# A change to a kernel

A Trainium2 kernel in raw Bass. Each change is traced through the code before it is run; then its result is given, and at the end why.

## The inputs

From the reference program:

~~~python
kernel_name = 'mk_decoder_preln_d4_seqx_r8_0bc415'
~~~

The reference program's inputs, by name, type and shape:

~~~text
x: float32 [8, 56, 128]
ctx_1024: float32 [8, 1500, 128]
mask_BxS2_ik0: int32 [8, 1500]
L0_attn_in_proj_w: float32 [384, 128]
L0_attn_in_proj_b: float32 [384]
L0_attn_out_w: float32 [128, 128]
L0_attn_out_b: float32 [128]
L0_attn_lin1_w: float32 [512, 128]
L0_attn_lin1_b: float32 [512]
L0_attn_lin2_w: float32 [128, 512]
L0_attn_lin2_b: float32 [128]
L0_attn_ln1_g: float32 [128]
L0_attn_ln1_b: float32 [128]
L0_attn_ln2_g: float32 [128]
L0_attn_ln2_b: float32 [128]
L0_xattn_Wq: float32 [128, 128]
L0_xattn_Wkv: float32 [256, 128]
L0_xattn_Wout: float32 [128, 128]
L0_ffn_ln_g: float32 [128]
L0_ffn_ln_b: float32 [128]
L0_ffn_Wq: float32 [128, 1024]
L0_ffn_Wk: float32 [128, 1024]
L0_ffn_Wv: float32 [128, 1024]
L0_ffn_q_scale: float32 [16, 1, 64]
L0_ffn_k_scale: float32 [16, 1, 64]
L0_ffn_Wo: float32 [1024, 128]
L0_ffn_gate_w: float32 [128, 8]
L0_ffn_gate_b: float32 [8]
L0_ffn_w1: float32 [8, 128, 512]
L0_ffn_b1: float32 [8, 512]
L0_ffn_w2: float32 [8, 512, 128]
L0_ffn_b2: float32 [8, 128]
L1_attn_norm1_w: float32 [128]
L1_attn_Wq: float32 [128, 128]
L1_attn_Wk: float32 [128, 128]
L1_attn_Wv: float32 [128, 128]
L1_attn_beta_w: float32 [128, 1]
L1_attn_beta_b: float32 [1]
L1_attn_Wo: float32 [128, 128]
L1_attn_alpha_logit: float32 [128]
L1_attn_norm2_w: float32 [128]
L1_attn_w_gate: float32 [128, 256]
L1_attn_w_up: float32 [128, 256]
L1_attn_w_down: float32 [256, 128]
L1_ffn_Wg: float32 [128, 8]
L1_ffn_W1: float32 [8, 128, 512]
L1_ffn_b1: float32 [8, 512]
L1_ffn_W2: float32 [8, 512, 128]
L1_ffn_b2: float32 [8, 128]
L2_attn_w_norm: float32 [128]
L2_attn_W_in: float32 [512, 128]
L2_attn_W_dt: float32 [256, 256]
L2_attn_b_dt: float32 [256]
L2_attn_W_out: float32 [128, 256]
L2_xattn_q_w: float32 [128, 128]
L2_xattn_q_b: float32 [128]
L2_xattn_k_w: float32 [128, 128]
L2_xattn_k_b: float32 [128]
L2_xattn_v_w: float32 [128, 128]
L2_xattn_v_b: float32 [128]
L2_ffn_weight: float32 [128, 128]
L3_attn_time_decay: float32 [64]
L3_attn_time_first: float32 [64]
L3_attn_W_key: float32 [64, 128]
L3_attn_W_value: float32 [64, 128]
L3_attn_W_output: float32 [128, 64]
L3_attn_W_shift: float32 [128, 128]
L3_attn_shift_gate: float32 [128]
L3_attn_ln_w: float32 [128]
L3_attn_ln_b: float32 [128]
L3_xattn_Wq: float32 [128, 128]
L3_xattn_bq: float32 [128]
L3_xattn_Wk: float32 [128, 128]
L3_xattn_bk: float32 [128]
L3_xattn_Wv: float32 [128, 128]
L3_xattn_bv: float32 [128]
L3_xattn_Wo: float32 [128, 128]
L3_xattn_bo: float32 [128]
L3_ffn_router: float32 [128, 8]
L3_ffn_experts_gate: float32 [8, 128, 64]
L3_ffn_experts_up: float32 [8, 128, 64]
L3_ffn_experts_down: float32 [8, 64, 128]
L3_ffn_shared_gate: float32 [128, 128]
L3_ffn_shared_up: float32 [128, 128]
L3_ffn_shared_down: float32 [128, 128]
~~~

## The kernel

This version passes the check below. Parts that the changes do not touch are left out, as marked.

~~~python
import concourse.bass as bass
from concourse import mybir
from contextlib import ExitStack
import math
import numpy as np
B, S, D = 8, 56, 128
T = B * S
SK = 1500
KP, KJ = 125, 12
E, F = 8, 512
FC = F // 128
TT, NT = 112, 4
# ... lines 13 to 52 left out
BIG0 = [("wq", 1024), ("wk", 1024), ("wv", 1024), ("wo", 1024), ("w1", E * F), ("w2", E * F)]
NBIG = sum(n for _, n in BIG0)
XL = [
    dict(name="l0x", hd=16, G=4, R=32, K1=128, K2=128, halves=1, rope=True, scale=0.25, valid=0),
    dict(name="l2x", hd=8, G=8, R=16, K1=65, K2=97, halves=2, rope=False, scale=1 / math.sqrt(8), valid=1),
    dict(name="l3x", hd=8, G=8, R=16, K1=65, K2=97, halves=2, rope=False, scale=8 ** -0.5, valid=2),
# ... lines 59 to 63 left out
    two = cfg["halves"] == 2
# ... lines 65 to 81 left out
        self.per = per
    def at(self, L, b, k=0):
# ... lines 84 to 98 left out
def build(nc, small, big0, big1, ctx, mrow, mcol, rope, out, scratch):
# ... lines 100 to 104 left out
    with es:
# ... lines 106 to 108 left out
        def sem(name):
            if name not in made:
                made[name] = es.enter_context(nc.semaphore(name))
            return made[name]
# ... lines 113 to 121 left out
        def wb(name, a, n):
            return WB[:, BAT[name] + a:BAT[name] + a + n]
        X = w("x")
        IDN = w("ident")
        Y = sb("Y", [128, T])
        Z = sb("Z", [128, T])
# ... lines 128 to 130 left out
        KS = sb("KS", [128, 2, 12000 + 288], f16)
        KS32 = KS[:, :, :].rearrange("p a n -> p (a n)").bitcast(f32)
        R = sb("R", [128, 2 * KJ * D + 2 * SK + SK])
        CT = R[0:KP, 0:2 * KJ * D].rearrange("p (a j d) -> p a j d", a=2, j=KJ)
        KHL = R[:, 2 * KJ * D:2 * KJ * D + 2 * SK].bitcast(f16).rearrange(
            "p (a h n) -> p a h n", a=2, h=2)
        CTH = R[:, 2 * KJ * D + 2 * SK:].bitcast(f16).rearrange("p (h n) -> p h n", h=2)
# ... lines 138 to 155 left out
        PS = es.enter_context(nc.psum_tensor("PS", [128, 8, 512], f32))
# ... lines 157 to 160 left out
        def bank(n, cols=T, p=128):
            return PS[0:p, n, 0:cols]
# ... lines 163 to 176 left out
        V, A, G, PE = nc.vector, nc.scalar, nc.gpsimd, nc.tensor
        def mm(out_, l, r, start=True, stop=True, skip=False):
            return PE.matmul(out_, l, r, start=start, stop=stop, skip_group_check=skip)
# ... lines 180 to 194 left out
        def norm_act(act, name, src, eps, ready=None):
# ... lines 196 to 207 left out
            for h in range(2):
                act.wait_ge(sem("act_chain"), logs[h])
                A.activation(half(RS, h), half(RS, h), ACT.Exp, scale=-0.5).then_inc(sem("rstd_ready"), 1)
# ... lines 211 to 234 left out
        q0, k0, v0 = R[:, 0:T], R[:, T:2 * T], R[0:S, 2 * T:2 * T + 1024]
        QB = R[:, 1920:1920 + 1792].rearrange("p (a n) -> p a n", a=2)
        SM = R[:, 3712:3712 + 1792].rearrange("p (a n) -> p a n", a=2)
        VN = Z[0:S, 0:256].rearrange("p (a n) -> p a n", a=2)
        OG = R[0:S, 1920:1920 + 1024]
        H4 = R[:, 0:4 * T].rearrange("p (f t) -> p f t", f=FC)
        M16 = OM[0:S, 0, 0, 0:16]
        D16 = OM[0:S, 0, 0, 16:32]
        def l0a_pe(pe):
# ... lines 244 to 271 left out
            for b in range(B):
                last = PE.transpose(PS[:, 4, b * S:(b + 1) * S], OG[:, b * 128:(b + 1) * 128], IDN[0:S, 0:S])
            last.then_inc(sem("l0a_ot"), 1)
            pe.wait_ge(sem("l0a_a"), 1)
            mm(bank(5), w("l0a_out"), R[:, 4000:4000 + T]).then_inc(sem("l0a_o"), 1)
# ... lines 277 to 285 left out
        def l0a_act(act):
# ... lines 287 to 290 left out
            A.activation(v0.rearrange("p (a n) -> p a n", a=2), PS[0:S, 4:6, :], ACT.Copy).then_inc(sem("l0a_kv"), 1)
            for b in range(B):
                act.wait_ge(sem("l0a_less"), b + 1)
                A.activation(SM[0:S, b % 2, :], SM[0:S, b % 2, :], ACT.Exp).then_inc(sem("l0a_exp"), 1)
# ... lines 295 to 310 left out
        MROW = KS32[0:8, 0:SK].bitcast(i32)
        R16 = KS[0:8, 1, 0:2 * SK].rearrange("p (v k) -> p v k", v=2)
        KT32 = VA[:, 0, 0:2 * B * KJ].bitcast(i32)
        def masks_dve(dve):
            V.tensor_copy(IDH[:, :], IDN)
# ... lines 316 to 322 left out
        def l0a_dve(dve):
# ... lines 324 to 351 left out
            V.tensor_scalar(R[:, 4000:4000 + T], bank(4), 1 / math.sqrt(S), None, ALU.mult).then_inc(sem("l0a_a"), 1)
# ... lines 353 to 380 left out
        CTX = R[:, 0:2 * SK].bitcast(f16).rearrange("p (a h k) -> p a h k", a=2, h=2)
# ... lines 382 to 418 left out
        def x_sp(sp, L):
# ... lines 420 to 425 left out
            def stack_k(i, u, b, half):
# ... lines 427 to 429 left out
                for n in range(4):
                    sp.dma_start(ks(cfg, u)[cfg["R"] * n:cfg["R"] * (n + 1), g0:g0 + gs, :],
                                 kscr[u, :, n % 2, :].rearrange("(g p) n -> p g n", p=cfg["R"])[:, g0:g0 + gs, :]
# ... lines 433 to 436 left out
            def step(i, u, b, has_d, has_c, has_b):
# ... lines 438 to 450 left out
                if has_c:
# ... lines 452 to 454 left out
                    for h in range(2):
                        for n in range(4):
                            r0 = cfg["R"] * n + cfg["hd"] * h
# ... lines 458 to 493 left out
        def x_pe(pe, L, ahead=False):
# ... lines 495 to 506 left out
            def step(i, u, b, has_d, has_c, has_b):
# ... lines 508 to 516 left out
                def short(kind, c):
# ... lines 518 to 530 left out
                    elif kind == "T":
                        if c == 0:
                            pe.wait_ge(sem(f"ctx_in{u2}"), dma_at(L, i2, C_DMAS))
                        for k in range(4):
                            last = PE.transpose(PS[:, n, k * KP:(k + 1) * KP], CT[:, u2, 4 * c + k, :], IDN[0:KP, 0:KP])
                        last.then_inc(sem("t_ready"), 1)
                        before[n] = [(sem("t_copied"), THREE.at(L, b + 2, c + 1))]
                    elif kind in "KR":
# ... lines 539 to 548 left out
                        done = 2 * c + (kind == "R") + 1 if cfg["rope"] else c + 1
# ... lines 550 to 623 left out
        def x_act(act, L, ahead=False):
# ... lines 625 to 629 left out
            def step(i, u, b, has_d, has_c, has_b):
                i1, u1 = later(i, u, 1)
                i2, u2 = later(i, u, 2)
                for scores, maxima, other in slots(cfg):
                    if has_d:
                        for m in scores:
                            act.wait_ge(sem("s_ready"), UNITS.at(L, b, m + 1 + CLEAR))
                            act.wait_ge(sem("p_ready"), UNITS.at(L, b, m - 3 + 4))
                            A.activation(PH[:, m % 4, :, 0:S],
                                         PS[0:KP, score_bank(m), 0:T].rearrange("p (h t) -> p h t", h=8), ACT.Exp)
                            act.wait_ge(*low_done(L, b, m - 2))
                            A.activation(PR[m % 2][0:KP, :], PS[0:KP, score_bank(m), 0:T], ACT.Exp
                                         ).then_inc(sem("e_ready"), 1)
                    for kind, c in other:
                        if kind == "V" and has_c:
                            act.wait_ge(sem("v_ready"), THREE.at(L, b + 1, c + 1))
                            v, high, low = v_halves(cfg, banks[kind, c], u1, c)
                            A.activation(high, v, ACT.Copy).then_inc(sem("v_high"), 1)
                        if kind == "T" and has_b:
# ... lines 649 to 652 left out
                            A.activation(CTH[:, 0, c * 500:(c + 1) * 500], PS[:, banks[kind, c], 0:500], ACT.Copy
# ... lines 654 to 660 left out
                        if kind == "G" and has_b:
                            act.wait_ge(sem("g_ready"), ONE.at(L, b + 3))
                            A.activation(GC[:, one(b + 2), :], PS[:, one(banks[kind, c]), 0:128], ACT.Copy
                                         ).then_inc(sem("g_copied"), 1)
                        if kind == "SH" and has_c:
                            act.wait_ge(sem("sh_ready"), SHIFTS.at(L, b + 1, c + 1))
                            row = SR[96:97, u1, :] if cfg["rope"] else QS[96:97, u1, c * 512:(c + 1) * 512]
                            A.activation(row, PS[96:97, banks[kind, c], :], ACT.Copy).then_inc(sem("sh_copied"), 1)
# ... lines 669 to 673 left out
        def x_dve(dve, L, ahead=False):
# ... lines 675 to 694 left out
            def step(i, u, b, has_d, has_c, has_b):
                i1, u1 = later(i, u, 1)
                i2, u2 = later(i, u, 2)
                for scores, maxima, other in slots(cfg):
# ... lines 699 to 707 left out
                    for kind, c in other:
# ... lines 709 to 726 left out
                        if kind in "KR" and has_b:
                            src = PS[:, banks[kind, c], 0:500]
                            if cfg["rope"]:
                                r = int(kind == "R")
# ... lines 731 to 777 left out
        def x_pool(pool, L):
            cfg = XL[L]
            if L == 1:
                pool.wait_ge(*x_is(6))
                for u in range(2):
                    link(pool, "pool_chain", G.memset(KS32[64:128, u * 6144:u * 6144 + 4 * SK], 0.0))
                    link(pool, "pool_chain", G.memset(KS32[96:97, u * 6144:u * 6144 + 4 * SK], ONE_ONE))
# ... lines 785 to 812 left out
        def l0x_end_pe(pe):
            pe.wait_ge(sem("f_copied"), folds(0, B + 1))
            mm(bank(2), w("l0x_out"), AO[:, 1:, :]).then_inc(sem("x_out"), 1)
        def l0x_end_dve(dve):
            dve.wait_ge(sem("x_out"), 1)
            V.tensor_tensor(X, X, bank(2), ALU.add).then_inc(sem("x_ready"), 1)
        CF = sb("CF", [8, T])
        HR = KS32[:, 4096:4096 + 3 * T].rearrange("p (a t) -> p a t", a=3)
        TK = sb("TK", [TT, 12, NT, 8])
        TI = sb("TI", [TT, NT, 8], u32)
        TS = sb("TS", [TT, 8, NT])
        ROUTER_AT = {"l0f": 1, "l1f": 2, "l3f": 3}
        MOE_AT = {"l0f": 0, "l1f": 1}
        def moe_pe(pe, nm, hin):
            pe.wait_ge(sem("router_cf"), ROUTER_AT[nm])
            def coefficients(e):
                if e >= 2:
                    pe.wait_ge(sem("moe_hg"), (MOE_AT[nm] * E + e - 1) * FC)
                mm(bank(e % 2), bc(w("ident", e, 1, 8), 8, 128), CF[:, :]).then_inc(sem("moe_bc"), 1)
            def down(m):
                pe.wait_ge(sem("moe_hg"), MOE_AT[nm] * E * FC + m + 1)
                mm(bank(6), wb("w2", m * 128, 128), HR[:, m % 3, :], m == 0, False).then_inc(sem("moe_dn"), 1)
            for m in range(E * FC):
                if m % FC == 0:
                    coefficients(m // FC)
                if m >= 4:
                    pe.wait_ge(sem("moe_hid"), MOE_AT[nm] * E * FC + m - 3)
                mm(bank(2 + m % 4), wb("w1", m * 128, 128), hin).then_inc(sem("moe_up"), 1)
                if m >= 2:
                    down(m - 2)
            down(E * FC - 2)
            down(E * FC - 1)
            mm(bank(6), w(nm + "_b2", 0, 128, 8), CF[:, :], False, True).then_inc(sem("moe_sum"), 1)
        def moe_act(act, nm, func):
            for m in range(E * FC):
                act.wait_ge(sem("moe_up"), MOE_AT[nm] * E * FC + m + 1)
                if m >= 3:
                    act.wait_ge(sem("moe_dn"), MOE_AT[nm] * E * FC + m - 2)
                A.activation(HR[:, m % 3, :], bank(2 + m % 4), func, bias=w(nm + "_b1", m, 1)
                             ).then_inc(sem("moe_hid"), 1)
        def moe_dve(dve, nm):
            for m in range(E * FC):
                if m % FC == 0:
                    dve.wait_ge(sem("moe_bc"), MOE_AT[nm] * E + m // FC + 1)
                dve.wait_ge(sem("moe_hid"), MOE_AT[nm] * E * FC + m + 1)
                V.tensor_tensor(HR[:, m % 3, :], HR[:, m % 3, :], bank(m // FC % 2), ALU.mult
                                ).then_inc(sem("moe_hg"), 1)
        def router_pe(pe, nm, hin, weights, bias=None):
            for j in range(NT):
                dst = PS[0:TT, 7, j * 8:(j + 1) * 8]
                last = mm(dst, hin[:, j * TT:(j + 1) * TT], w(weights), True, bias is None)
                if bias is not None:
                    last = mm(dst, w("ones", 0, TT, 1), w(bias, 0, 8, 1), False, True)
            last.then_inc(sem("router_logits"), 1)
        def to_experts_pe(pe, nm, mats):
            pe.wait_ge(sem("router_route"), ROUTER_AT[nm])
            for k, n in enumerate(mats):
                for j in range(NT):
                    last = PE.transpose(PS[0:8, 2 + k, j * TT:(j + 1) * TT], TK[:, n, j, :], IDN[0:TT, 0:TT])
            last.then_inc(sem("router_byexp"), 1)
        def col(k):
            return bc(TS[:, k, :].unsqueeze(2), TT, NT, 8)
        def softmax_dve(dve, nm, top=False):
            dve.wait_ge(sem("router_logits"), ROUTER_AT[nm])
            link(dve, "dve_chain", V.tensor_copy(TK[:, 0], PS[0:TT, 7, 0:32].rearrange("p (j e) -> p j e", j=NT)))
            link(dve, "dve_chain", V.tensor_reduce(TS[:, 0, :], TK[:, 0], AX.X, ALU.max))
            V.tensor_tensor(TK[:, 1], TK[:, 0], col(0), ALU.subtract).then_inc(sem("router_gless"), 1)
            if top:
                for j in range(NT):
                    link(dve, "dve_chain", V.max(TK[:, 4, j, :], TK[:, 0, j, :]))
                    link(dve, "dve_chain", V.max_index(TI[:, j, :], TK[:, 4, j, :], TK[:, 0, j, :]))
                link(dve, "dve_chain", V.tensor_copy(TK[:, 5], TI[:, :, :]))
                for k in range(2):
                    link(dve, "dve_chain", V.tensor_tensor(
                        TK[:, 2 + k], bc(w("iota", p=TT).unsqueeze(1), TT, NT, 8),
                        bc(TK[:, 5, :, k:k + 1], TT, NT, 8), ALU.is_equal))
            dve.wait_ge(sem("router_gexp"), ROUTER_AT[nm])
            link(dve, "dve_chain", V.tensor_reduce(TS[:, 1, :], TK[:, 1], AX.X, ALU.add))
            link(dve, "dve_chain", V.reciprocal(TS[:, 1, :], TS[:, 1, :]))
        def softmax_act(act, nm):
# ... lines 893 to 905 stand in the diff
            normed(pe, "l0f_1")
            pe.wait_ge(sem("big0_in"), 96)
            def squares(m):
                pe.wait_ge(sem("l0f_sq"), m + 1)
                if m >= 2:
                    pe.wait_ge(sem("l0f_rs"), m - 1)
                mm(bank(4 + m % 2), w("half"), RQ[:, m % 4, :]).then_inc(sem("l0f_ss"), 1)
            for m in range(16):
                if m >= 4:
                    pe.wait_ge(sem("l0f_qk"), m - 3)
                mm(bank(RAW[m % 4]), wb("wq", m * 128, 128), Z[:, :]).then_inc(sem("l0f_raw"), 1)
                if m >= 2:
                    squares(m - 2)
            squares(14)
# ... lines 920 to 929 stand in the diff
                if b >= 2:
                    pe.wait_ge(sem("l0f_sb"), b - 1)
                for g in range(8):
                    for h in range(2):
                        last = mm(PS[64 * h:64 * h + 64, 2 + b % 2, g * S:(g + 1) * S],
                                  QK[64 * h:64 * h + 64, g, b, :], QK[64 * h:64 * h + 64, 8 + g, b, 0:S])
                last.then_inc(sem("l0f_s"), 1)
            values(0)
            scores(0)
            for b in range(B):
# ... lines 940 to 950 stand in the diff
                pe.wait_ge(sem("l0f_pt"), b + 1)
                pe.wait_ge(sem("l0f_vs"), b + 1)
# ... lines 953 to 962 stand in the diff
                last = mm(bank(2), wb("wo", g * 128, 128), OA[:, g, :], g == 0, g == 7)
            last.then_inc(sem("l0f_proj"), 1)
            norm_pe(pe, "l0f_2", Z[:, :], (sem("l0f_z"), 1))
            normed(pe, "l0f_2")
            router_pe(pe, "l0f", Y[:, :], "l0f_gate", "row_gb")
            to_experts_pe(pe, "l0f", (2,))
            moe_pe(pe, "l0f", Y[:, :])
            norm_pe(pe, "l0f_3", Z[:, :], (sem("l0f_z"), 2))
        def l0f_act(act):
            norm_act(act, "l0f", X, 1e-5)
            norm_act(act, "l0f_1", None, 1e-5)
            def inverse(m):
                act.wait_ge(sem("l0f_ss"), m + 1)
                if m >= 4:
                    act.wait_ge(sem("l0f_qk"), m - 3)
                link(act, "act_chain", A.activation(RR[:, m % 4, :], bank(4 + m % 2), ACT.Ln, bias=1e-12))
                A.activation(RR[:, m % 4, :], RR[:, m % 4, :], ACT.Exp, scale=-0.5).then_inc(sem("l0f_rs"), 1)
            for m in range(16):
                act.wait_ge(sem("l0f_raw"), m + 1)
                if m >= 4:
                    act.wait_ge(sem("l0f_ss"), m - 3)
                A.activation(RQ[:, m % 4, :], bank(RAW[m % 4]), ACT.Square).then_inc(sem("l0f_sq"), 1)
                if m >= 2:
                    inverse(m - 2)
            inverse(14)
            inverse(15)
            for b in range(B):
# ... lines 990 to 1002 stand in the diff
            norm_act(act, "l0f_3", None, 1e-5)
        def l0f_pool(pool):
            pool.wait_ge(*x_is(2))
            G.memset(QK[:, 0:8, :, S:SP2], 0.0).then_inc(sem("l0f_clear"), 1)
        def l0f_dve(dve):
            norm_dve(dve, "l0f", X, Y[:, :])
            norm_dve(dve, "l0f_1", Y[:, :], Z[:, :], w("l0f_g"), w("l0f_c"))
            for m in range(16):
                dve.wait_ge(sem("l0f_rs"), m + 1)
                V.scalar_tensor_tensor(QK[:, m, :, 0:S], bank(RAW[m % 4]).rearrange("p (b t) -> p b t", b=B),
                                       w("l0f_qs" if m < 8 else "l0f_ks", m % 8, 1),
                                       RR[:, m % 4, :].rearrange("p (b t) -> p b t", b=B), ALU.mult, ALU.mult
                                       ).then_inc(sem("l0f_qk"), 1)
            m8, d8 = MM[:, 0, :], RD[:, 0, :]
            def less(b):
# ... lines 1018 to 1024 stand in the diff
                link(dve, "dve_chain", V.tensor_reduce(m8, s, AX.X, ALU.max))
                V.tensor_tensor(s, s, bc(m8.unsqueeze(2), 128, 8, S), ALU.subtract).then_inc(sem("l0f_sb"), 1)
            def keep(b):
                dve.wait_ge(sem("l0f_o"), b + 1)
                V.tensor_copy(OA[:, :, b * S:(b + 1) * S], bank(b % 2).rearrange("p (g t) -> p g t", g=8)
                              ).then_inc(sem("l0f_oc"), 1)
# ... lines 1031 to 1037 stand in the diff
                if b + 1 < B:
                    less(b + 1)
                if b:
                    keep(b - 1)
            keep(B - 1)
            dve.wait_ge(sem("l0f_proj"), 1)
            V.tensor_copy(Z[:, :], bank(2)).then_inc(sem("l0f_z"), 1)
            norm_dve(dve, "l0f_2", Z[:, :], Y[:, :], w("l0f_g"), w("l0f_c"))
            softmax_dve(dve, "l0f")
            V.tensor_tensor(TK[:, 2], TK[:, 1], col(1), ALU.mult).then_inc(sem("router_route"), 1)
            dve.wait_ge(sem("router_byexp"), ROUTER_AT["l0f"])
            V.tensor_copy(CF[:, :], bank(2, T, 8)).then_inc(sem("router_cf"), 1)
            moe_dve(dve, "l0f")
            dve.wait_ge(sem("moe_sum"), 1)
            V.tensor_copy(Z[:, :], bank(6)).then_inc(sem("l0f_z"), 1)
            norm_dve(dve, "l0f_3", Z[:, :], Z[:, :], w("l0f_g"), w("l0f_c"))
            normed(dve, "l0f_3")
            V.tensor_tensor(X, X, Z[:, :], ALU.add).then_inc(sem("x_ready"), 1)
        def piece(n, cols=T, p=128):
            return KS32[0:p, n * 512:n * 512 + cols]
        lq, lkn, lkb, lbt, lnr, ld0, ld1, lve = (piece(n) for n in range(8))
        (mN1, mN1T, mE, mQA, mP2, mP2T, mY1, mY2, mP4, mDT, mM, mMT, mM2, mM2T, mM4T) = (
            piece(8 + n, T, TT) for n in range(15))
        RW = R[0:TT, 0:2560].rearrange("p (a n) -> p a n", a=5)
        AL = sb("AL", [128, 4])
        def tile(ap, j, n=TT):
            return ap[:, j * n:(j + 1) * n]
        def l1a_pe(pe):
            norm_pe(pe, "l1a", X, x_is(3))
            pe.wait_ge(sem("rest_in"), 16)
            norm_pe(pe, "l1a_1", None, None)
            normed(pe, "l1a_1")
            for n, name in enumerate(("l1a_k", "l1a_beta", "l1a_q", "l1a_v")):
                mm(bank(2 + n), w(name), Z[:, :]).then_inc(sem("l1a_proj"), 1)
            pe.wait_ge(sem("l1a_ksq"), 1)
            mm(bank(6), w("ones"), SQ[:, :]).then_inc(sem("l1a_kss"), 1)
            def products(k, *jobs):
                pe.wait_ge(sem("l1a_sb"), k)
                for n, l, r, cols in jobs:
                    for j in range(NT):
                        last = mm(PS[0:TT, n, j * cols:(j + 1) * cols], tile(l, j), tile(r, j, cols))
                last.then_inc(sem("l1a_done"), 1)
            products(1, (2, lkb, lkn, TT), (3, lkn, lkb, TT), (4, lkn, lq, TT))
            pe.wait_ge(sem("l1a_vb"), 1)
            for j in range(NT):
                last = PE.transpose(PS[0:TT, 5, j * 128:(j + 1) * 128], tile(lve, j), IDN)
            last.then_inc(sem("l1a_vt"), 1)
            products(2, (2, mN1T, mN1, TT), (3, mN1, mN1T, TT))
            products(3, (4, mP2, mY1, TT), (6, mP2T, mP2, TT))
            products(4, (2, mP4, mY2, TT))
            products(5, (3, mDT, mE, TT), (4, mE, mDT, TT), (6, mDT, RW[:, 0], 128))
            products(6, (2, mMT, mM, TT), (5, mM, mMT, TT))
            products(7, (3, mM2, mM2T, TT))
            products(8, (4, mM4T, RW[:, 1], 128))
            products(9, (6, mM2T, RW[:, 2], 128))
            products(10, (7, mMT, RW[:, 3], 128))
            pe.wait_ge(sem("l1a_sb"), 11)
            for j in range(NT):
                last = mm(PS[:, 2, j * TT:(j + 1) * TT], tile(RW[:, 4], j, 128), tile(mQA, j))
            last.then_inc(sem("l1a_done"), 1)
            pe.wait_ge(sem("l1a_sb"), 12)
            mm(bank(3), w("l1a_o"), lq).then_inc(sem("l1a_done"), 1)
            norm_pe(pe, "l1a_2", None, None)
            normed(pe, "l1a_2")
            for n in range(2):
                mm(bank(2 + n), w("l1a_gate", n * 128, 128), Y[:, :]).then_inc(sem("l1a_mlp"), 1)
                mm(bank(4 + n), w("l1a_up", n * 128, 128), Y[:, :]).then_inc(sem("l1a_mlp"), 1)
            for n in range(2):
                pe.wait_ge(sem("l1a_hid"), n + 1)
                last = mm(bank(6), w("l1a_down", n * 128, 128), piece(n), n == 0, n == 1)
            last.then_inc(sem("l1a_mlp"), 1)
        def l1a_act(act):
            norm_act(act, "l1a", X, 1e-5)
            norm_act(act, "l1a_1", Y[:, :], 1e-6, (sem("norm_ready"), NORM_AT["l1a"]))
            act.wait_ge(sem("l1a_proj"), 1)
            A.activation(SQ[:, :], bank(2), ACT.Square).then_inc(sem("l1a_ksq"), 1)
            act.wait_ge(sem("l1a_proj"), 2)
            A.activation(AL[:, 0:1], w("l1a_alpha"), ACT.Sigmoid).then_inc(sem("l1a_gates"), 1)
            A.activation(lbt, bank(3), ACT.Sigmoid, bias=w("l1a_bb")).then_inc(sem("l1a_gates"), 1)
            act.wait_ge(sem("l1a_kss"), 1)
# ... lines 1118 to 1185 left out
        LX = R[0:S, 0:1024]
        LX8 = LX.rearrange("p (b n) -> p b n", b=B)
        LXP = PS[0:S, 2:4, :].rearrange("p a (b n) -> p a b n", b=4)
        def l1x_pe(pe):
# ... lines 1190 to 1195 left out
            for b in range(B):
                last = PE.transpose(PS[:, 4, b * S:(b + 1) * S], LX[:, b * 128:(b + 1) * 128], IDN[0:S, 0:S])
            last.then_inc(sem("l1x_t"), 1)
        def l1x_act(act):
            norm_act(act, "l1x", X, 1e-5)
            act.wait_ge(sem("l1x_less"), 1)
            A.activation(LX, LX, ACT.Exp, scale=1 / math.sqrt(D)).then_inc(sem("l1x_e"), 1)
# ... lines 1203 to 1217 left out
        E8 = R[0:8, 0:6 * T].rearrange("p (a t) -> p a t", a=6)
# ... lines 1219 to 1255 left out
        def r(n, k=1):
            return R[:, n * T:(n + k) * T]
        SCAN = [SK + n * T for n in range(3)] + [2 * KJ * D + SK + n * T for n in range(6)]
        def scan(n):
            return R[:, SCAN[n]:SCAN[n] + T] if n < 9 else AO[:, 1:, :].rearrange("p b t -> p (b t)")
# ... lines 1261 to 1308 left out
        XQ = R[0:TT, 0:512]
        XQ4 = XQ.rearrange("p (j n) -> p j n", j=NT)
        def l2f_pe(pe):
# ... lines 1312 to 1317 left out
            PE.transpose(PS[:, 3, 0:128], R[:, 512:640], IDN).then_inc(sem("l2f_t"), 1)
            pe.wait_ge(sem("l2f_made"), 2)
            for j in range(NT):
                last = PE.transpose(PS[:, 4, j * TT:(j + 1) * TT], XQ[:, j * 128:(j + 1) * 128], IDN[0:TT, 0:TT])
            last.then_inc(sem("l2f_t"), 1)
            pe.wait_ge(sem("l2f_made"), 4)
            mm(bank(5), R[:, 768:896], R[:, 896:896 + T]).then_inc(sem("l2f_y"), 1)
        def l2f_act(act):
            norm_act(act, "l2f", X, 1e-5)
        def l2f_dve(dve):
            norm_dve(dve, "l2f", X, Y[:, :])
            c = AL
            wt, tq, t2 = w("l2f_w"), R[:, 512:640], R[:, 640:768]
# ... lines 1331 to 1347 left out
            V.tensor_copy(R[:, 768:896], PS[:, 3, 0:128]).then_inc(sem("l2f_made"), 1)
            dve.wait_ge(sem("l2f_t"), 2)
            V.tensor_copy(R[:, 896:896 + T], bank(4)).then_inc(sem("l2f_made"), 1)
# ... lines 1351 to 1355 left out
        def state(n):
            return R[0:ST, 2 * KJ * D + SK + n * T:2 * KJ * D + SK + (n + 1) * T]
# ... lines 1358 to 1369 left out
        def l3a_act(act):
            A.activation(GD[:, 0:1], w("l3a_gate"), ACT.Sigmoid).then_inc(sem("l3a_vecs"), 1)
            A.activation(GD[0:ST, 2:3], w("l3a_first", p=ST), ACT.Exp).then_inc(sem("l3a_vecs"), 1)
            A.activation(GD[0:ST, 3:4], w("l3a_decay", p=ST), ACT.Exp).then_inc(sem("l3a_vecs"), 1)
# ... lines 1374 to 1379 left out
            A.activation(state(0), state(0), ACT.Exp, scale=VEC[0:ST, 0:1]).then_inc(sem("l3a_sig"), 1)
# ... lines 1381 to 1551 left out
    row = np.arange(128)
# ... lines 1553 to 1561 left out
    same, near = t // S == s // S, t // 7 == s // 7
# ... lines 1563 to 1660 left out
~~~

## The check

Each version is built for the chip and then run in the instruction-level simulator with its race detector on. The run must end, and the outputs must be finite and agree with the reference within bounds. A version can fail by a data race, a semaphore race, a deadlock, NaN or inf, wrong values, a read of memory that it has not written, or a refusal by the build. The simulator fills memory that was never written with NaN and refuses most reads of bytes that still belong to an earlier tile.

## Change 1, to the kernel above

~~~diff
--- before.py
+++ after.py
@@ -893,13 +893,13 @@
             act.wait_ge(sem("router_gless"), ROUTER_AT[nm])
             A.activation(TK[:, 1], TK[:, 1], ACT.Exp).then_inc(sem("router_gexp"), 1)
         QK = KS32[:, 0:8192].rearrange("p (m b t) -> p m b t", m=16, b=B)
-        VS = KS32[0:S, 8192:10240].rearrange("p (a n) -> p a n", a=2)
-        PT = KS32[0:S, 10240:12288].rearrange("p (a n) -> p a n", a=2)
+        VS = KS32[:, 8192:9216].rearrange("p (a n) -> p a n", a=2)
+        PT = KS32[:, 9216:10240].rearrange("p (a n) -> p a n", a=2)
         RR = R[:, 0:4 * T].rearrange("p (a n) -> p a n", a=4)
         RQ = R[:, 4 * T:8 * T].rearrange("p (a n) -> p a n", a=4)
         RAW = (2, 3, 6, 7)
-        SB2 = R[:, 0:2 * T].rearrange("p (a n) -> p a n", a=2)
-        OA = R[:, 2 * T:10 * T].rearrange("p (g t) -> p g t", g=8)
+        SB2 = R[:, 0:1024].rearrange("p (a g t) -> p a g t", a=2, g=8)
+        OA = R[:, 4 * T:12 * T].rearrange("p (g t) -> p g t", g=8)
         def l0f_pe(pe):
             norm_pe(pe, "l0f", X, x_is(2))
             norm_pe(pe, "l0f_1", Y[:, :], (sem("norm_ready"), NORM_AT["l0f"]))
@@ -920,10 +920,12 @@
             squares(15)
             pe.wait_ge(sem("l0f_qk"), 16)
             def values(b):
-                if b:
-                    pe.wait_ge(sem("l0f_vs"), b)
-                for n in range(2):
-                    last = mm(PS[0:S, 6 + n, :], Z[:, b * S:(b + 1) * S], wb("wv", n * 512, 512))
+                if b >= 2:
+                    pe.wait_ge(sem("l0f_vs"), b - 1)
+                by_parity = wb("wv", 0, 1024).rearrange("p (k e n) -> p e k n", k=4, e=2)
+                for e in range(2):
+                    last = mm(PS[64 * e:64 * e + S, 6 + b % 2, :].rearrange("p (k n) -> p k n", k=4),
+                              Z[:, b * S:(b + 1) * S], by_parity[:, e])
                 last.then_inc(sem("l0f_v"), 1)
             def scores(b):
                 pe.wait_ge(sem("l0f_clear"), 1)
@@ -940,11 +942,11 @@
                 if b + 1 < B:
                     scores(b + 1)
                 pe.wait_ge(sem("l0f_p"), b + 1)
-                if b:
-                    pe.wait_ge(sem("l0f_pt"), b)
-                for g in range(8):
-                    last = PE.transpose(PS[0:S, 4 + g // 4, g % 4 * 128:g % 4 * 128 + 128],
-                                        SB2[:, b % 2, g * S:(g + 1) * S], IDN)
+                if b >= 2:
+                    pe.wait_ge(sem("l0f_pt"), b - 1)
+                for k in range(4):
+                    last = PE.transpose(PS[:, 4 + b % 2, k * 128:(k + 1) * 128],
+                                        SB2[:, b % 2, 2 * k:2 * k + 2, :].rearrange("p g t -> p (g t)"), IDN)
                 last.then_inc(sem("l0f_t"), 1)
                 if b + 1 < B:
                     values(b + 1)
@@ -953,10 +955,11 @@
                 if b >= 2:
                     pe.wait_ge(sem("l0f_oc"), b - 1)
                 for g in range(8):
+                    k, keys = g // 2, slice(64 * (g % 2), 64 * (g % 2) + S)
                     for h in range(2):
                         last = mm(PS[64 * h:64 * h + 64, b % 2, g * S:(g + 1) * S],
-                                  VS[:, b % 2, (2 * g + h) * 64:(2 * g + h + 1) * 64],
-                                  PT[:, b % 2, g * 128 + 64 * h:g * 128 + 64 * h + S])
+                                  VS[keys, b % 2, (2 * k + h) * 64:(2 * k + h + 1) * 64],
+                                  PT[keys, b % 2, k * 128 + 64 * h:k * 128 + 64 * h + S])
                 last.then_inc(sem("l0f_o"), 1)
             pe.wait_ge(sem("l0f_oc"), B)
             for g in range(8):
@@ -990,13 +993,13 @@
                 act.wait_ge(sem("l0f_v"), b + 1)
                 if b >= 2:
                     act.wait_ge(sem("l0f_o"), b - 1)
-                A.activation(VS[:, b % 2, :].rearrange("p (a n) -> p a n", a=2), PS[0:S, 6:8, :], ACT.Copy
-                             ).then_inc(sem("l0f_vs"), 1)
+                A.activation(VS[0:S, b % 2, :], PS[0:S, 6 + b % 2, :], ACT.Copy)
+                A.activation(VS[64:64 + S, b % 2, :], PS[64:64 + S, 6 + b % 2, :], ACT.Copy).then_inc(sem("l0f_vs"), 1)
                 act.wait_ge(sem("l0f_sb"), b + 1)
-                A.activation(SB2[:, b % 2, :], SB2[:, b % 2, :], ACT.Exp).then_inc(sem("l0f_e"), 1)
+                s = SB2[:, b % 2, :, 0:S]
+                A.activation(s, s, ACT.Exp).then_inc(sem("l0f_e"), 1)
                 act.wait_ge(sem("l0f_t"), b + 1)
-                A.activation(PT[:, b % 2, :].rearrange("p (a n) -> p a n", a=2), PS[0:S, 4:6, :], ACT.Copy
-                             ).then_inc(sem("l0f_pt"), 1)
+                A.activation(PT[0:64 + S, b % 2, :], PS[0:64 + S, 4 + b % 2, :], ACT.Copy).then_inc(sem("l0f_pt"), 1)
             norm_act(act, "l0f_2", None, 1e-5)
             softmax_act(act, "l0f")
             moe_act(act, "l0f", ACT.Gelu_apprx_tanh)
@@ -1018,7 +1021,7 @@
                 dve.wait_ge(sem("l0f_s"), b + 1)
                 if b >= 2:
                     dve.wait_ge(sem("l0f_t"), b - 1)
-                s = SB2[:, b % 2, :].rearrange("p (g t) -> p g t", g=8)
+                s = SB2[:, b % 2, :, 0:S]
                 link(dve, "dve_chain", V.scalar_tensor_tensor(
                     s, bank(2 + b % 2).rearrange("p (g t) -> p g t", g=8), 10.0,
                     bc(w("causal").unsqueeze(1), 128, 8, S), ALU.mult, ALU.add))
@@ -1031,7 +1034,7 @@
             less(0)
             for b in range(B):
                 dve.wait_ge(sem("l0f_e"), b + 1)
-                s = SB2[:, b % 2, :].rearrange("p (g t) -> p g t", g=8)
+                s = SB2[:, b % 2, :, 0:S]
                 link(dve, "dve_chain", V.tensor_reduce(d8, s, AX.X, ALU.add))
                 link(dve, "dve_chain", V.reciprocal(d8, d8))
                 V.tensor_tensor(s, s, bc(d8.unsqueeze(2), 128, 8, S), ALU.mult).then_inc(sem("l0f_p"), 1)
~~~

### Trace

**Step 1: the hunks in order.**
- Views: `VS` and `PT` become 128-partition views of `KS32`, columns 8192:9216 and 9216:10240. `SB2` becomes R 0:1024 as (2, 8, 64). `OA` moves from R 2T:10T to R 4T:12T.
- `values`: PSUM bank 6 + b%2, with two matmuls at output partitions 64e. The wait on `l0f_vs` is now for b >= 2, count b-1.
- Transposes: four of [128, 128] into bank 4 + b%2. The wait on `l0f_pt` is now for b >= 2, count b-1.
- Output products: `keys` takes partitions 0:56 or 64:120 by the parity of g.
- ScalarE: two V copies, the exp on a strided view, and one 120-partition copy into `PT`.
- VectorE: `s` is now `SB2[:, b % 2, :, 0:S]` in `less` and in the normalising loop.

**Step 2: extents.** `KS` holds 2 × 12288 f16, so `KS32` has 12288 words per partition. `QK` ends at 8192 and `PT` at 10240, inside it. With T = 448, `OA` covers 1792:5376. R has 3072 + 3000 + 1500 = 7572 words, so it fits. 2 × 8 × 64 = 1024 matches `SB2`. `SB2` and `OA` are disjoint.

**Step 3: who wrote the pad columns of `SB2`?** VectorE writes only t = 0:56 of each 64, yet the transpose reads `SB2[:, b % 2, 2 * k:2 * k + 2, :]`, all 128 columns. Could columns 56..63 be unwritten? R 0:1024 lies under `RR` = R 0:1792. ScalarE filled `RR` slots 0, 1 and 2 completely, on 128 partitions, through `A.activation(RR[:, m % 4, :], ..., ACT.Exp, scale=-0.5)`. The pads are therefore written, with inverse roots of x + 1e-12, which are finite for non-negative sums. They stay harmless if no product reads them (step 4). Order: the Exp increments `l0f_rs`, VectorE waits on it and increments `l0f_qk`, and PE waits for `l0f_qk` 16 before any transpose. Both the bytes and their order are established.

**Step 4: where do the pads go?** In transpose k, input column 64·(g%2) + t becomes output partition 64·(g%2) + t. Pads land on partitions 56..63 and 120..127. The copy `PT[0:64 + S, ...]` takes 0..119, so 56..63 are copied, all written by the transpose. Products read partitions 0:56 and 64:120 only, so no pad enters a sum.

**Step 5: index mapping of V.** `wv` column = 256k + 128e + n. `by_parity[:, e]` is (4, 128), 512 moving columns, and its result column is 128k + n. For g = 2k + e and half h, the old column 64(2g + h) = 256k + 128e + 64h becomes column 128k + 64h on partitions 64e onward. The product reads `(2 * k + h) * 64` = 128k + 64h there. For g = 5, h = 1: k = 2, e = 1, partitions 64:120, columns 320:384; the old start 704 = 512 + 128 + 64 agrees.

**Step 6: index mapping of the probabilities.** Transpose column k·128 + r holds query row r = 64h + q. The product reads `k * 128 + 64 * h` for S columns, on partitions of parity g%2. Contraction is over 56 keys, with both operands starting at the same partition, 0 or 64. The output slice is unchanged.

**Step 7: `values` waits.** b = 0 goes to bank 6 and b = 1 to bank 7, with no wait. Those banks last held `RAW` data read by VectorE; `pe.wait_ge(sem("l0f_qk"), 16)` covers the reads. At b = 2 the wait is `l0f_vs` >= 1, given by ScalarE after it copied b = 0 out of bank 6. At b = 7 it is >= 6, and trip 5 was the last user of bank 7. One increment per trip matches.

**Step 8: the first V copy has no increment.** Could `l0f_vs` arrive before the copy on partitions 0:56 has landed? The increment is attached to the second ScalarE copy, an engine instruction. The Trainium skill's PSUM page states that the ScalarE queue is strict FIFO and that engine-attached updates fire on completion. The two copies touch different partitions and neither reads the other's output, so no same-engine read-after-write arises. The ordering rests on FIFO execution.

**Step 9: transposes and `PT`.** Bank 4 at b = 0 was last read by ScalarE's Ln in `inverse`, which is before `l0f_rs` and so before `l0f_qk` 16. At b = 2 `l0f_pt` >= 1 means bank 4 has been copied; at b = 7 >= 6 means bank 5. Overwriting slot b%2 of `VS` or `PT` follows `l0f_o` >= b-1, reached when products b-2 finished. No cycle appears: with b = 1, `values(1)` needs nothing from ScalarE, and the later waits look two trips back.

**Step 10: rewriting `SB2`.** `less(b)` waits `l0f_t` >= b-1 for b >= 2, after transposes b-2 read that slot. `less(1)` reaches 512:1024, partly `RR` slot 2, which VectorE itself last read at m = 14. Exp then waits `l0f_sb`, and normalising waits `l0f_e`. That chain carries over.

**Step 11: `OA`.** `keep(0)` writes 1792 onward, over `RQ`, whose reads by PE precede its `l0f_o` increment. The newly used 4480:5376 lies in the l0x view `KHL`. Its readers are in omitted lines; the l0f stage starts behind `x_is(2)`, and the printed end of l0x waits for the folds before `x_ready`. Nothing printed reuses those words before `l0f_proj`.

**Step 12: operand legality.** Output start partition 64 with 56 rows, operand starts 0 and 64, and a 3-D moving operand of 512 columns: each keeps to one bank and to 32-aligned starts. The second 56-partition ScalarE copy uses start 64 on both sides. Nothing illegal shows.

**Step 13: row tiles in one bank.** g = 0 uses operand rows from 0 and g = 1 rows from 64, and both write bank b%2, quadrants 0 and 1 for h = 0, with nothing between them. The Trainium skill's PSUM page says TensorE writes from different row tiles of one tiling mode into one bank × quadrant collide on the chip. The old code had all keys at row 0, so the hazard is new. `scores` is no precedent, since its row tile 64h writes partitions 64h. The columns g·S are disjoint, and both writes come from one engine's queue. Whether the simulator's detector treats this as a conflict is not shown by any printed line, so it stays open and is the main threat.

**Step 14: weighing.** Values, initialisation, counts and extents close. The riskiest new read, the pads of `SB2`, is closed by the `RR` Exp together with the wait for `l0f_qk` 16. The one remaining fault is the row-tile bank conflict, possible under B if the detector models concurrent row tiles. The byte ranges are disjoint and the queue is single, so a pass is the likelier forecast.

Verdict before the run: it passes the check (chance of passing: 72 in 100).

### Result

The version failed with a data race.

~~~text
PsumBankConflict: PSUM bank conflict (core 0): PE WRITE(PS) and the earlier PE WRITE(PS) both use PSUM bank 0, partitions 0-31, and nothing orders them: the earlier instruction is PE instruction #2552 and engine PE is only synchronized with PE instructions through #2549. PSUM collision: two Tensor Engine matmuls from different row tiles (stationary operands at SBUF partitions 0 and 64, tiling mode 64x64) write the same PSUM bank quadrant (partitions 0-63 and 0-63) without ordering. The PE array runs different row tiles of one tiling mode concurrently; on trn2 this is NRT error 1004 (PSUM_COLLISION) at 4 or more fp32 columns per matmul and silently wrong sums at 1-2 columns.
Prior Instruction I-8814 :  PE Matmult wait:S[l0f_vs]>=1 out=[dt.float32@PS_set:[[4096, 64], [1, 56]]] in=[dt.float32@KS_set+9216:[[12288, 56], [1, 56]], dt.float32@KS_set+8192:[[12288, 56], [1, 64]]] start_tensor_calc=True stop_tensor_calc=True tile_size=(64, 64) tile_position=(0, 0) 
Current Instruction I-8816 :  PE Matmult out=[dt.float32@PS_set+56:[[4096, 64], [1, 56]]] in=[dt.float32@KS_set+795648:[[12288, 56], [1, 56]], dt.float32@KS_set+794624:[[12288, 56], [1, 64]]] start_tensor_calc=True stop_tensor_calc=True tile_size=(64, 64) tile_position=(64, 0) 
  Fi
~~~

## Trying a fix

Step 13 found it: PE #2552 (I-8814, tile (0, 0), g = 0) and I-8816 (tile (64, 0), g = 1) write bank 0, partitions 0-63, unordered. A repair must order the parities by completion; `l0f_o`, raised once per parity, does so without extra PSUM.

~~~diff
--- before.py
+++ after.py
@@ -955,11 +955,15 @@
                 if b >= 2:
                     pe.wait_ge(sem("l0f_oc"), b - 1)
-                for g in range(8):
-                    k, keys = g // 2, slice(64 * (g % 2), 64 * (g % 2) + S)
-                    for h in range(2):
-                        last = mm(PS[64 * h:64 * h + 64, b % 2, g * S:(g + 1) * S],
-                                  VS[keys, b % 2, (2 * k + h) * 64:(2 * k + h + 1) * 64],
-                                  PT[keys, b % 2, k * 128 + 64 * h:k * 128 + 64 * h + S])
-                last.then_inc(sem("l0f_o"), 1)
+                for e in range(2):
+                    if e:
+                        pe.wait_ge(sem("l0f_o"), 2 * b + 1)
+                    keys = slice(64 * e, 64 * e + S)
+                    for k in range(4):
+                        g = 2 * k + e
+                        for h in range(2):
+                            last = mm(PS[64 * h:64 * h + 64, b % 2, g * S:(g + 1) * S],
+                                      VS[keys, b % 2, (2 * k + h) * 64:(2 * k + h + 1) * 64],
+                                      PT[keys, b % 2, k * 128 + 64 * h:k * 128 + 64 * h + S])
+                    last.then_inc(sem("l0f_o"), 1)
             pe.wait_ge(sem("l0f_oc"), B)
             for g in range(8):
@@ -993,5 +997,5 @@
                 act.wait_ge(sem("l0f_v"), b + 1)
                 if b >= 2:
-                    act.wait_ge(sem("l0f_o"), b - 1)
+                    act.wait_ge(sem("l0f_o"), 2 * (b - 1))
                 A.activation(VS[0:S, b % 2, :], PS[0:S, 6 + b % 2, :], ACT.Copy)
                 A.activation(VS[64:64 + S, b % 2, :], PS[64:64 + S, 6 + b % 2, :], ACT.Copy).then_inc(sem("l0f_vs"), 1)
@@ -1029,5 +1033,5 @@
                 V.tensor_tensor(s, s, bc(m8.unsqueeze(2), 128, 8, S), ALU.subtract).then_inc(sem("l0f_sb"), 1)
             def keep(b):
-                dve.wait_ge(sem("l0f_o"), b + 1)
+                dve.wait_ge(sem("l0f_o"), 2 * (b + 1))
                 V.tensor_copy(OA[:, :, b * S:(b + 1) * S], bank(b % 2).rearrange("p (g t) -> p g t", g=8)
                               ).then_inc(sem("l0f_oc"), 1)
~~~

All row-0 products of a trip now complete before a row-64 product starts, and `l0f_oc` already orders the next use of that bank. `l0f_o` rises twice per trip, so its two readers wait for doubled counts; a reader in a left-out line would break, which is unlikely. PE waits only for its own earlier matmuls, so no cycle arises. The run stopped early in the attention loop, so a later fault could still show. Chance of passing: 88 in 100.

The patched version passed the check.

The run confirms that ordering the two parities by completion satisfies the check; the patched version was not run on a chip. It cures the fault, giving up the overlap of even-g and odd-g products within a trip. "A repair must order the parities by completion" is too strong: by the rule, one bank per parity, with a `keep` that reads both banks and a wait for it at every b >= 1, would also mend it. That no left-out line reads `l0f_o` was a guess.

## Why change 1 failed

The rule is by PSUM bank × quadrant: TensorE writes from different row tiles of one tiling mode may not reach one quadrant of one bank at the same time, and issue order does not prevent it. The Trainium skill's PSUM page and the message agree on this. Before the change `VS` and `PT` lay on `KS32[0:S, ...]`, so all these products used one row tile. The 56-column matmuls exceed the four-column threshold, so a chip would raise error 1004.

The trace in hindsight. Step 13 found the exact pair, bank and rule, yet left it open because no printed line showed "Whether the simulator's detector treats this as a conflict". Step 14 kept it as the one remaining fault but discounted it with "The byte ranges are disjoint and the queue is single", although the page cited in step 13 says the guard is by bank × quadrant, not by address, and puts row tiles of TensorE outside what queue order protects. The check lists a data race, and the rule was on the page, so this failure could be forecast from `keys` and the destination `PS[64 * h:64 * h + 64, b % 2, g * S:(g + 1) * S]`.

Step 12 is true of each matmul taken alone, but such a check cannot show a conflict between two of them. Step 13's remark that `scores` is no precedent is right.

The patched run showed no second fault; the pad reads of step 3 stand unchanged in the patched version.

To carry over. When a change moves some matmul contractions to another start partition, list the row tile, PSUM bank and output quadrants of the matmuls that no wait separates. Two row tiles of one tiling mode in one bank and quadrant need ordering by completion, or separate banks or quadrants, even with disjoint columns on one queue.
